# A change to a kernel

A Trainium2 kernel in raw Bass. Each change is traced through the code before it is run; then its result is given, and at the end why.

## The inputs

From the reference program:

~~~python
kernel_name = 'mk_seq_postln_d1_jaxref_r4_20d2d7'
~~~

The reference program's inputs, by name, type and shape:

~~~text
L0_attn_x: float32 [16, 512, 512]
L0_attn_W_to_kv: float32 [128, 512]
L0_attn_W_compress: float32 [64, 128]
L0_attn_ln_gamma: float32 [64]
L0_attn_ln_beta: float32 [64]
L0_attn_W_q_comp: float32 [64, 64]
L0_attn_W_kv_comp: float32 [128, 64]
L0_attn_W_comp2lat: float32 [128, 64]
L0_attn_W_out_res: float32 [512, 128]
L0_attn_b_out_res: float32 [512]
L0_ffn_gate_w: float32 [64, 512]
L0_ffn_w_gate: float32 [64, 512, 256]
L0_ffn_w_up: float32 [64, 512, 256]
L0_ffn_w_down: float32 [64, 256, 512]
~~~

## The kernel

This version passes the check below. Parts that the changes do not touch are left out, as marked.

~~~python
from contextlib import ExitStack
import concourse.bass as bass
from concourse import mybir
F32 = mybir.dt.float32
F32R = mybir.dt.float32r
BF16 = mybir.dt.bfloat16
F16 = mybir.dt.float16
I32 = mybir.dt.int32
U32 = mybir.dt.uint32
ALU = mybir.AluOpType
ACT = mybir.ActivationFunctionType
AX = mybir.AxisListType
P = 128
SEQS, SEQ, D = 16, 512, 512
TOKENS = SEQS * SEQ
LAT, DC = 128, 64
E, TOPK, CAP, FF = 64, 8, 256, 256
KD = D // P
KF = FF // P
JT = SEQ // P
PAIRS = SEQS // 2
TILES = 2 * JT
HALVES = CAP // P
BLOCKS = E * HALVES
ROW = D + E
DUMMY = CAP
EPS = 1e-5
LOG_TINY = -104.0
# ... lines 29 to 34 stand in the diff
    table = nc.dram_tensor("token_table", [TOKENS + DUMMY, ROW], F32, kind="Internal").ap()
    total = nc.dram_tensor("running_sum", [TOKENS + DUMMY, D], F32, kind="Internal").ap()
    ctx = ExitStack()
    alone = ExitStack()
    sems = {}
    places = []
    def sb(name, shape, dt=F32):
        return ctx.enter_context(nc.sbuf_tensor(name, shape, dt))
    def sb1(name, shape, dt=F32):
        return alone.enter_context(nc.sbuf_tensor(name, shape, dt))
    def S(name):
        return sems[name]
    def wait(eng, name, per, q, k):
        value = q * per + k
        if isinstance(value, int) and value <= 0:
            return
        eng.wait_ge(S(name), value)
    def wait_apart(eng, *waits):
        for name, per, q, k in waits:
            wait(eng, name, per, q, k)
        if not all(isinstance(q, int) for _, _, q, _ in waits):
            n = len(places)
            places.append(waits[0][0])
            if eng.engine == nc.vector.engine:
                nc.vector.memset(scrap_v[:, n:n + 1], 0.0)
            else:
                nc.gpsimd.tensor_tensor(scrap_p[:, n:n + 1], eps_pow[:, 0:1], eps_pow[:, 0:1], ALU.add
                                        ).then_inc(S("scrap_written"), 1)
    def tile_at(p, m, lag):
        d = m - lag
        return p + d // TILES, d % TILES
    def live(q):
        return not isinstance(q, int) or 0 <= q < PAIRS
    with ctx:
# ... lines 69 to 79 left out
        eps_pow = sb("eps_pow", [P, TILES])
        eps_add = sb("eps_add", [P, TILES])
        scrap_v = sb("scrap_v", [P, 64])
        scrap_p = sb("scrap_p", [P, 64])
        bias_sb = sb("bias_sb", [P, D])
# ... lines 85 to 87 left out
        w_kv_sb = sb("w_kv_sb", [LAT, D])
        w_comp_sb = sb("w_comp_sb", [LAT, DC])
        w_c2l_sb = sb("w_c2l_sb", [LAT, 2 * DC])
        w_sum = sb("w_sum", [LAT, D])
        w_x = sb("w_x", [P, KD, DC + E])
        w_in, gate_sb = w_x[:, :, 0:DC], w_x[:, :, DC:DC + E]
        w_out = sb("w_out", [P, D])
        w_outT = sb("w_outT", [P, KD, P])
        w_out_gate = sb("w_out_gate", [P, E])
        w_in_mean = sb("w_in_mean", [P, KD])
# ... lines 98 to 104 stand in the diff
        ids = sb("ids", [P, BLOCKS])
        ids_t = sb("ids_t", [P, BLOCKS])
        rows_u = sb("rows_u", [P, BLOCKS], U32)
        W_GU, W_DN = KD * 2 * FF, KF * D
# ... lines 109 to 113 left out
        gate_act = x_sb[:, 0, :]
        h_sb = x_sb[:, 1, :]
        ye = x_sb[:, 3:3 + 2 * HALVES, :]
# ... lines 117 to 125 stand in the diff
        c_var = sb1("c_var", [P, TILES])
        c_rstd = sb1("c_rstd", [P, TILES])
        c_norm = sb1("c_norm", [P, TILES, DC])
        chT = sb1("chT", [P, SEQ])
        turned = sb1("turned", [P, 4, SEQ])
        qT = sb1("qT", [P, SEQ])
        kT = sb1("kT", [P, SEQ])
# ... lines 133 to 135 left out
        exp_inv = sb1("exp_inv", [P, TILES])
        probs = sb1("probs", [P, 2, SEQ])
# ... lines 138 to 145 stand in the diff
        y_shift = sb1("y_shift", [P, TILES])
        x_gate_in = sb1("x_gate_in", [P, TILES, E])
# ... lines 148 to 150 left out
        logits = sb1("logits", [P, TILES, E])
        l_max = sb1("l_max", [P, TILES])
        l_cen = sb1("l_cen", [P, TILES, E])
        l_exp = sb1("l_exp", [P, TILES, E])
# ... lines 155 to 183 left out
        h_lo = sb("h_lo", [P, 2, KF * CAP], F32R)
# ... lines 185 to 190 stand in the diff
            "const_loaded", "dummy_stored", "earlier_done", "exp_done", "f_mv_done", "f_rstd_done",
            "f_stats_done", "f_var_done", "final_done", "folded", "gate_centred", "gate_done",
# ... lines 193 to 214 stand in the diff
            return (m % 2) * JT + m // 2
# ... lines 216 to 221 left out
        def rounds(eng, body):
# ... lines 223 to 229 left out
        def after(g, r, n=1):
            return g + (r + n) // 2, (r + n) % 2
        def exists(g):
            return not isinstance(g, int) or 0 <= g <= LAST
        def experts(eng, body):
            body(0)
            body(1)
            with eng.Fori(2, LAST - 1) as g:
# ... lines 238 to 243 stand in the diff
        rowp_t = table[0:TOKENS, D:ROW].rearrange("(q s p) d -> q p s d", s=TILES, p=P)
        sum_t = total[0:TOKENS, :].rearrange("(q s p) d -> q s p d", s=TILES, p=P)
        sum3 = total[0:TOKENS, :].rearrange("(r s p) d -> r p s d", s=FINAL, p=P)
        out3 = out.rearrange("(r s p) d -> r p s d", s=FINAL, p=P)
        @block.sync
        def _(sp):
            def load_x(q, m):
                sp.dma_start(x_sb[:, m, :], x_t[bass.ds(q, 1), slot_of(m), :, :].rearrange("a p d -> p (a d)")
                             ).then_inc(S("x_loaded%d" % m), 16)
# ... lines 253 to 267 left out
            sp.dma_start(w_sum[:, :], w_resT).then_inc(S("w_fold2_loaded"), 16)
            sp.dma_start(w_c2l_sb[:, :], w_c2l).then_inc(S("w_fold2_loaded"), 16)
# ... lines 270 to 278 left out
            sp.dma_start(bias_sb[:, :], bias[0:1, :].to_broadcast([P, D])).then_inc(S("bias_loaded"), 16)
# ... lines 280 to 286 left out
            for h in range(DUMMY // P):
                rows = slice(TOKENS + h * P, TOKENS + (h + 1) * P)
                sp.dma_start(table[rows, 0:D], zeros[:, :]).then_inc(S("dummy_stored"), 16)
                sp.dma_start(table[rows, D:ROW], zeros[:, 0:E]).then_inc(S("dummy_stored"), 16)
                sp.dma_start(total[rows, :], zeros[:, :]).then_inc(S("dummy_stored"), 16)
            def body(p):
                for m in range(TILES):
                    if m == 3 and live(p + 2) and (not isinstance(p, int) or p + 2 >= 1):
                        if not isinstance(p, int) or p + 2 < PAIRS:
                            wait(sp, "compressed", 2, p + 1, 2)
                            load_xT(p + 2)
                    q, t = tile_at(p, m, LAG_X1)
                    if live(q):
                        wait(sp, "x1_done", TILES, q, t + 1)
                        sp.dma_start(row_t[bass.ds(q, 1), slot_of(t), :, 0:D].rearrange("a p d -> p (a d)"),
                                     x1_sb[:, t, :]).then_inc(S("x1_stored%d" % t), 16)
                        sp.dma_start(sum_t[bass.ds(q, 1), slot_of(t), :, :].rearrange("a p d -> p (a d)"),
                                     x1_sb[:, t, :]).then_inc(S("x1_stored%d" % t), 16)
                    q, t = tile_at(p, m, LAG_OUT + 1)
                    if live(q) and (not isinstance(q, int) or q + 1 < PAIRS):
                        wait(sp, "res_done", TILES, q, t + 1)
                        load_x(q + 1, t)
                    if m == 7 and live(p - 1):
                        wait(sp, "probs_done", 1, p - 1, 1)
                        sp.dma_start(rowp_t[bass.ds(p - 1, 1), :, :, :].rearrange("a p s e -> p (a s) e"),
                                     r_probs[:, :, :]).then_inc(S("probs_stored"), 16)
# ... lines 313 to 322 left out
            def next_gu(g, r):
                if exists(g):
                    wait(sp, "gu_hi_done", 2, g, r - 1)
                    wait(sp, "gu_lo_done", 2, g, r - 1)
                    load_gu(g, r)
            def pair(g):
                for r in range(2):
                    next_gu(*after(g, r, 3))
                    if exists(g + 1):
                        wait(sp, "dn_hi_done", 2, g, r + 1)
                        wait(sp, "dn_lo_done", 2, g, r + 1)
                        load_dn(g + 1, r)
            next_gu(1, 0)
# ... lines 336 to 359 stand in the diff
            for k in range(KD):
# ... lines 361 to 390 left out
            def body(p):
                for m in range(TILES):
                    q, t = tile_at(p, m, LAG_PROBS)
                    if live(q):
                        wait(pe, "exp_done", TILES, q, t + 1)
                        wait(pe, "probsT_done", TILES, q, t)
# ... lines 397 to 399 left out
                        last.then_inc(S("probsT_ps"), 1)
                    j, b = m // 2, m % 2
                    if live(p):
                        if m == 0:
                            wait(pe, "qk_ready", 2, p, 2)
# ... lines 405 to 410 left out
                        nc.tensor.matmul(s_ps[:, P * j:n], ident_h[:, :], causal_h[:, :],
                                         start=False, stop=True).then_inc(S("scores_done"), 1)
                    q, t = tile_at(p, m, LAG_OUT)
                    if live(q):
                        part = slice(DC * (t % 2), DC * (t % 2) + DC)
                        wait(pe, "oT_done", TILES, q, t + 1)
# ... lines 417 to 422 left out
                    q3 = p - 2
# ... lines 424 to 445 left out
                    if live(q1):
                        if m <= 2:
# ... lines 448 to 450 left out
                            for s in range(3 * m, min(3 * m + 3, TILES)):
                                if s == JT:
                                    wait(pe, "v_done", 1, q1, 0)
                                at = (s % JT) * (DC + E)
# ... lines 455 to 488 left out
                    if live(q):
# ... lines 490 to 500 left out
                        last.then_inc(S("o_ps"), 1)
            rounds(pe, body)
            def tokens_in(g, r):
                wait(pe, "gathered%d" % r, 32, g, 32)
                for i in range(2):
                    wait(pe, "xg_lo_done", 4, g, 2 * r + i - 1)
                    for kk in range(2):
                        for h in range(HALVES):
                            k = 2 * i + kk
                            at = CAP * kk + P * h
# ... lines 511 to 513 left out
            def up(g, r):
                wait(pe, "gu_hi_done", 2, g, r + 1)
                wait(pe, "gu_lo_done", 2, g, r + 1)
                wait(pe, "xg_lo_done", 4, g, 2 * r + 2)
                wait(pe, "h_done", 2, g, r - 1)
                for u in range(2):
                    for f in range(KF):
                        for k in range(KD):
                            at = 2 * FF * k + FF * u + P * f
# ... lines 523 to 526 left out
                    last.then_inc(S("up_ps"), 1)
            def down(g, r):
                wait(pe, "dn_hi_done", 2, g, r + 1)
                wait(pe, "dn_lo_done", 2, g, r + 1)
                wait(pe, "h_lo_done", 2, g, r + 1)
                for h in range(HALVES):
                    wait(pe, "y_read%d" % h, 2, g, r)
                    for f in range(KF):
                        at = CAP * f + P * h
# ... lines 536 to 552 left out
        def _(dve):
            nc.vector.memset(proj[:, :, :], 0.0).then_inc(S("proj_zero"), 1)
            nc.vector.memset(zeros[:, :], 0.0).then_inc(S("zeros_ready"), 1)
            nc.vector.memset(earlier[:, :], 0.0).then_inc(S("earlier_done"), 1)
            nc.vector.memset(ids[:, :], 0.0)
# ... lines 558 to 563 stand in the diff
            nc.vector.reduce_sum(w_in_mean[:, :], w_in_ps, AX.X).then_inc(S("w_in_sum"), 1)
            dve.wait_ge(S("w_in_sum"), 1)
            for k in range(KD):
                last = nc.vector.tensor_scalar(w_in[:, k, :], w_in_mean[:, k:k + 1].to_broadcast([P, DC]), -1.0 / DC,
                                               None, ALU.mult)
# ... lines 569 to 571 left out
            dve.wait_ge(S("w_fold2_loaded"), 32)
# ... lines 573 to 593 left out
            def body(p):
                for m in range(TILES):
                    if live(p):
                        wait(dve, "scores_done", TILES, p, m + 1)
# ... lines 598 to 600 left out
                    q, t = tile_at(p, m, LAG_PROBS)
# ... lines 602 to 604 left out
                    q, t = tile_at(p, m, LAG_OUT)
                    if live(q):
                        wait(dve, "out_ps", TILES, q, t + 1)
# ... lines 608 to 619 stand in the diff
                            wait(dve, "c_sq_done", 2, q1, 2)
                            nc.vector.reduce_sum(c_ssq[:, :], c_sq[:, :, :], AX.X).then_inc(S("c_ssq_done"), 1)
                            wait(dve, "c_ssq_done", 1, q1, 1)
                            wait(dve, "c_rstd_done", 1, q1, 0)
                            nc.vector.tensor_scalar(c_var[:, :], c_ssq[:, :], 1.0 / DC, EPS, ALU.mult, ALU.add
                                                    ).then_inc(S("c_var_done"), 1)
                        if m in (5, 6):
                            for i in (2 * (m - 5), 2 * (m - 5) + 1):
                                wait(dve, "proj_ps", 4, q1, i + 1)
                                wait(dve, "qk_ready", 2, q1, 0)
                                nc.vector.tensor_mul(turned[:, i, :], bank[1 - i % 2][:, :], rope_sb[:, i, :]
                                                     ).then_inc(S("turned_done"), 1)
                    q3 = p - 2
                    if live(q3):
                        if m == 0:
                            wait(dve, "pos_ps", 1, q3, 1)
                            wait(dve, "slot_done", 1, q3, 0)
# ... lines 637 to 643 left out
                            wait(dve, "choice_sum", 1, q3, 1)
                            nc.vector.tensor_add(earlier[:, :], earlier[:, :], c_choice[:, :]).then_inc(S("earlier_done"), 1)
                        if m == 1:
                            wait_apart(dve, ("slot_done", 1, q3, 1))
# ... lines 648 to 650 left out
                            wait(dve, "slot8_done", 1, q3, 1)
                            nc.vector.tensor_scalar(slot_i[:, :, :], slot8[:, :, :], -1.0, None, ALU.add
                                                    ).then_inc(S("slot_i_done"), 1)
                            wait(dve, "slot_i_done", 1, q3, 1)
# ... lines 655 to 657 left out
                            wait(dve, "split_done", 1, q3, 1)
                            nc.vector.tensor_copy(block_h[:, :, :], block_i[:, :, :])
                            nc.vector.tensor_copy(place_h[:, :, :], place_i[:, :, :]).then_inc(S("split_f_done"), 1)
                        if 2 <= m <= 5:
                            c = m - 2
                            if c == 0:
                                wait(dve, "split_f_done", 1, q3, 1)
                            if c >= 2:
                                wait(dve, "hot_used", 4, q3, c - 1)
# ... lines 667 to 673 left out
                    if m == 3 and live(q1):
# ... lines 675 to 677 left out
                        for b in range(2):
                            last = nc.vector.tensor_mul(of_seq(c_norm, b), wide(b)[:, :, 0:DC],
                                                        of_seq(c_rstd, b)[:, :, None].to_broadcast([P, JT, DC]))
                        last.then_inc(S("c_norm_done"), 1)
                    q3 = p - 1
# ... lines 683 to 693 stand in the diff
                            wait(dve, "l_exp_done", 1, q3, 1)
                            nc.vector.reduce_sum(l_sum[:, :], l_exp[:, :, :], AX.X).then_inc(S("l_sum_done"), 1)
                            wait(dve, "l_sum_done", 1, q3, 1)
                            wait(dve, "probs_done", 1, q3, 0)
                            nc.vector.reciprocal(l_inv[:, :], l_sum[:, :]).then_inc(S("l_inv_done"), 1)
                            for s in range(TILES):
                                last = nc.vector.max(top8[:, s, :], l_cen[:, s, :])
                            last.then_inc(S("top8_done"), 1)
                        if m == 7:
                            if isinstance(q3, int) and q3 == 0:
                                dve.wait_ge(S("dummy_stored"), 16 * 3 * (DUMMY // P))
                            wait_apart(dve, ("top8_done", 1, q3, 1))
# ... lines 706 to 708 left out
                            wait(dve, "l_left_done", 1, q3, 1)
                            wait(dve, "pos_ps", 1, q3, 0)
                            nc.vector.tensor_scalar(chosen[:, :, :], l_left[:, :, :], 0.5 * TAKEN, None, ALU.is_lt
                                                    ).then_inc(S("chosen_done"), 1)
                            wait(dve, "chosen_done", 1, q3, 1)
# ... lines 714 to 731 left out
            nc.vector.tensor_scalar(rows_u[:, :], ids_t[:, :], -1.0, None, ALU.add).then_inc(S("rows_step"), 1)
# ... lines 733 to 739 left out
            def tokens_lo(g, r):
                for i in range(2):
                    wait(dve, "xgT_ps", 4, g, 2 * r + i + 1)
                    wait(dve, "xg_hi_done", 4, g, 2 * r + i + 1)
                    wait(dve, "up_ps", 4, g, 2 * r - 2)
# ... lines 745 to 776 left out
            def product(g, r):
                wait(dve, "gate_done", 2, g, r + 1)
                wait(dve, "up_ps", 4, g, 2 * r + 2)
                wait(dve, "h_lo_done", 2, g, r)
                nc.vector.tensor_mul(h_sb, gate_act, bank[3 + 4 * r][:, :]).then_inc(S("h_done"), 1)
            def scale(g, r):
# ... lines 783 to 796 left out
            def pair(g):
                for r in range(2):
# ... lines 799 to 806 left out
                    if exists(g - 1):
                        scale(g - 1, r)
# ... lines 809 to 814 left out
            h_split(LAST, 1)
# ... lines 816 to 840 stand in the diff
                for m in range(TILES):
                    q, t = tile_at(p, m, LAG_PROBS)
                    if live(q):
                        wait(act, "probsT_ps", TILES, q, t + 1)
                        wait(act, "o_ps", TILES, q, t - 1)
                        n = P * (t // 2 + 1)
                        nc.scalar.copy(probsT[:, t % 2, 0:n], bank[4][:, 0:n]).then_inc(S("probsT_done"), 1)
                    if live(p):
                        wait(act, "max_done", TILES, p, m + 1)
                        wait(act, "probsT_ps", TILES, p, m - 1)
                        wait(act, "inv_done", TILES, p, m - 7)
                        n = P * (m // 2 + 1)
                        nc.scalar.activation(probs[:, m % 2, 0:n], bank[2 + m % 2][:, 0:n], ACT.Exp,
                                             bias=neg_max[:, m:m + 1], accum_out=exp_sum[:, m:m + 1]
                                             ).then_inc(S("exp_done"), 1)
                    q, t = tile_at(p, m, LAG_OUT)
                    if live(q):
# ... lines 858 to 860 left out
                        nc.scalar.activation(o_gate[:, slot_of(t), :], bank[5][:, 2 * P:2 * P + E], ACT.Copy,
                                             scale=exp_inv[:, t:t + 1]).then_inc(S("logits_done"), 1)
# ... lines 863 to 868 left out
                    if 3 <= m <= 6 and live(p - 2):
                        c = m - 3
                        wait(act, "hot_ones", 4, p - 2, c + 1)
                        for s in (2 * c, 2 * c + 1):
                            at = (s % 2) * (TOPK // 2)
# ... lines 874 to 887 stand in the diff
                    q, t = tile_at(p, m, LAG_PROBS)
                    if live(q):
                        wait(act, "o_ps", TILES, q, t + 1)
                        wait(act, "logits_ps", TILES, q, t - 1)
                        part = slice(DC * (t % 2), DC * (t % 2) + DC)
                        nc.scalar.copy(oT[part, :], bank[5][part, P * (t % 2):P * (t % 2 + 1)]
                                       ).then_inc(S("oT_done"), 1)
                    if m == 0 and live(p):
                        wait(act, "v_ps", 1, p, 1)
                        wait(act, "o_ps", TILES, p, 0)
                        nc.scalar.copy(v_sb[:, :, :].rearrange("p j c -> p (j c)"), bank[1][:, :]
                                       ).then_inc(S("v_done"), 1)
                    if m in (1, 2) and live(p + 1):
                        wait(act, "compressed", 2, p + 1, m)
                        wait(act, "c_ssq_done", 1, p + 1, 0)
                        nc.scalar.activation(of_seq(c_sq, m - 1), wide(m - 1)[:, :, 0:DC], ACT.Square
                                             ).then_inc(S("c_sq_done"), 1)
                    if m == 4 and live(p + 1):
                        wait(act, "chT_ps", 1, p + 1, 1)
# ... lines 907 to 912 stand in the diff
                for i in range(2):
                    wait(act, "xgT_ps", 4, g, 2 * r + i + 1)
                    wait(act, "up_ps", 4, g, 2 * r - 2)
                    nc.scalar.copy(xgT_hi[:, r, 2 * i:2 * i + 2, :].rearrange("p k c -> p (k c)"), bank[i][:, :]
                                   ).then_inc(S("xg_hi_done"), 1)
            def gu_split(g, r):
                wait(act, "gu_loaded%d" % r, 16, g, 16)
                wait(act, "up_ps", 4, g, 2 * r - 2)
                nc.scalar.copy(gu_hi[:, r, :], w_gu[:, r, :]).then_inc(S("gu_hi_done"), 1)
            def dn_split(g, r):
                wait(act, "dn_loaded%d" % r, 16, g, 16)
                wait(act, "y_done", 4, g, 2 * r - 2)
                nc.scalar.copy(dn_hi[:, r, :], w_dn[:, r, :]).then_inc(S("dn_hi_done"), 1)
# ... lines 926 to 929 left out
            def gate(g, r):
                wait(act, "up_ps", 4, g, 2 * r + 1)
                wait(act, "h_done", 2, g, r)
                nc.scalar.activation(gate_act, bank[2 + 4 * r][:, :], ACT.Silu).then_inc(S("gate_done"), 1)
            def scale(g, r):
# ... lines 935 to 937 left out
                nc.scalar.activation(ye[:, HALVES * r, :], bank[4][:, :], ACT.Copy,
                                     scale=w_slot[:, HALVES * r:HALVES * r + 1]).then_inc(S("y_read0"), 1)
# ... lines 940 to 943 left out
            def pair(g):
                for r in range(2):
# ... lines 946 to 949 left out
                    if exists(g - 1):
                        scale(g - 1, r)
# ... lines 952 to 955 left out
            experts(act, pair)
# ... lines 957 to 962 stand in the diff
            pool.wait_ge(S("started"), 1)
            pool.wait_ge(S("folded"), 1)
            nc.gpsimd.memset(scrap_p[:, :], 0.0).then_inc(S("scrap_written"), 1)
            def body(p):
                for m in range(TILES):
                    if m == 0 and live(p - 2):
                        wait(pool, "slot_sum", 1, p - 2, 1)
# ... lines 970 to 975 stand in the diff
                            wait(pool, "logits_scaled", 1, p - 1, 0)
                            nc.gpsimd.tensor_tensor(l_raw[:, :, :], o_gate[:, :, :], x_gate[:, :, :], ALU.add
                                                    ).then_inc(S("l_raw_done"), 1)
                        if live(p):
                            wait(pool, "x_gate_read", 2, p, 2)
                            wait(pool, "l_raw_done", 1, p, 0)
                            nc.gpsimd.tensor_tensor(x_gate[:, :, :], x_gate_in[:, :, :],
                                                    bias_gate[:, None, :].to_broadcast([P, TILES, E]), ALU.add
                                                    ).then_inc(S("x_gate_done"), 1)
                        if live(p - 1):
                            wait(pool, "l_raw_done", 1, p - 1, 1)
                            wait(pool, "l_cen_done", 1, p - 1, 0)
# ... lines 988 to 1016 stand in the diff
                        nc.gpsimd.tensor_tensor(c_rstd[:, :], c_var[:, :], eps_pow[:, :], ALU.pow
                                                ).then_inc(S("c_rstd_done"), 1)
                    if m == 6 and live(p - 1):
                        wait(pool, "l_inv_done", 1, p - 1, 1)
                        wait(pool, "probs_stored", 16, p - 1, 0)
# ... lines 1022 to 1031 stand in the diff
                wait_apart(pool, ("rows_ready", 2, g, r + 1), ("xgT_ps", 4, g, 2 * r - 2),
                           ("w_new_done", 2, g, r - 1))
                for h in range(HALVES):
                    nc.gpsimd.indirect_dma_start(
                        xg[:, HALVES * r + h, :], None, table[:, :],
                        bass.IndirectOffsetOnAxis(rows_get[:, HALVES * r + h:HALVES * r + h + 1], 0),
                        bounds_check=TOKENS + DUMMY - 1).then_inc(S("gathered%d" % r), 16)
            def scatter(g, r):
                wait_apart(pool, ("added%d" % (1 - r), 32, g, 32 * r), ("y_read0", 2, g, r + 1),
                           ("y_read1", 2, g, r + 1))
                for h in range(HALVES):
                    nc.gpsimd.indirect_dma_start(
# ... lines 1044 to 1046 left out
                        bounds_check=TOKENS + DUMMY - 1, compute_op=ALU.add).then_inc(S("added%d" % r), 16)
            pool.wait_ge(S("dummy_stored"), 16 * 3 * (DUMMY // P))
            pool.wait_ge(S("probs_stored"), 16 * PAIRS)
            for m in range(TILES):
                pool.wait_ge(S("x1_stored%d" % m), 32 * PAIRS)
            for n in range(3):
                gather(*after(0, 0, n))
            def pair(g):
                if not isinstance(g, int):
# ... lines 1056 to 1059 left out
                    if exists(g - 1):
                        scatter(g - 1, r)
# ... lines 1062 to 1074 stand in the diff
    inv = (f(1.0) / f(10000.0) ** (np.arange(0, DC, 2, dtype=f) / f(DC))).astype(f)
    angle = np.arange(SEQ, dtype=f)[:, None] * inv[None, :]
    cos, sin = np.cos(angle).astype(f).T, np.sin(angle).astype(f).T
    cos, sin = np.concatenate([cos, cos]), np.concatenate([-sin, sin])
    scale = f(DC ** -0.5)
    rope = np.stack([np.concatenate([a, a]) for a in (cos * scale, sin * scale, cos, sin)]).astype(f)
# ... lines 1081 to 1127 left out
~~~

## The check

Each version is built for the chip and then run in the instruction-level simulator with its race detector on. The run must end, and the outputs must be finite and agree with the reference within bounds. A version can fail by a data race, a semaphore race, a deadlock, NaN or inf, wrong values, a read of memory that it has not written, or a refusal by the build. The simulator fills memory that was never written with NaN and refuses most reads of bytes that still belong to an earlier tile.

## Change 1, to the kernel above

~~~diff
--- before.py
+++ after.py
@@ -29,6 +29,7 @@
 TAKEN = -1e30
 LAG_PROBS = 1
 LAG_OUT = 2
+LAG_VAR = 3
 LAG_X1 = 4
 def attention_router_moe(nc, xT, x, w_kv, w_compT, gamma, beta, w_proj, w_c2l, w_resT, bias, bias_col, gateT,
                          w_experts, rope, const, out):
@@ -98,7 +99,9 @@
         bias_cols = sb("bias_cols", [P, KD])
         bias_rep = sb("bias_rep", [P, KD, P])
         bias_gate = sb("bias_gate", [P, E])
-        minus_one = sb("minus_one", [P, 1])
+        minus_one = sb("minus_one", [P, 4])
+        inv_d = sb("inv_d", [P, 1])
+        neg_inv_d = sb("neg_inv_d", [P, 1])
         x_sb = sb("x_sb", [P, TILES, D])
         x1_sb = sb("x1_sb", [P, TILES, D])
         id_part = sb("id_part", [P, BLOCKS])
@@ -117,9 +120,11 @@
         w_new = sb("w_new", [P, 2 * HALVES])
         w_slot = sb("w_slot", [P, 2 * HALVES])
         f_stats = sb("f_stats", [P, 4, 6])
-        f_mv = sb("f_mv", [P, 4, 2])
+        f_mv = sb("f_mv", [P, 2, 4, 2])
         f_var = sb("f_var", [P, 4])
-        f_rstd = sb("f_rstd", [P, 4])
+        f_negmean = sb("f_negmean", [P, 4])
+        f_rstd = sb("f_rstd", [P, 2, 4])
+        f_shift = sb("f_shift", [P, 2, 4])
         xT_sb = sb1("xT_sb", [P, KD, TILES * P])
         c_sq = sb1("c_sq", [P, TILES, DC])
         c_ssq = sb1("c_ssq", [P, TILES])
@@ -138,8 +143,9 @@
         probsT = sb1("probsT", [P, 2, SEQ])
         oT = sb1("oT", [P, P])
         y_sb = sb1("y_sb", [P, 4, D])
-        y_stats = sb1("y_stats", [P, 2, 6])
-        y_mv = sb1("y_mv", [P, TILES, 2])
+        y_sum = sb1("y_sum", [P, TILES])
+        y_ssq = sb1("y_ssq", [P, TILES])
+        y_meansq = sb1("y_meansq", [P, 2])
         y_var = sb1("y_var", [P, 2])
         y_negmean = sb1("y_negmean", [P, 2])
         y_rstd = sb1("y_rstd", [P, TILES])
@@ -185,6 +191,7 @@
         bank = [ctx.enter_context(nc.psum_tensor(f"bank{i}", [P, 512], F32)) for i in range(8)]
         FINAL = 4
         ROUNDS3 = TOKENS // (FINAL * P)
+        RING = 4
         for name in (
             "bias_gate_ps", "bias_loaded", "c_norm_done", "c_rstd_done", "c_sq_done", "c_ssq_done",
             "c_var_done", "chT_done", "chT_ps", "choice_sum", "chosen_done", "compressed", "const_done",
@@ -193,22 +200,25 @@
             "gate_loaded", "gate_sum_ps", "h_done", "hot_done", "hot_ones", "hot_used", "id_part_done",
             "ids_done", "inv_done", "l_cen_done", "l_exp_done", "l_inv_done", "l_left_done", "l_max_done",
             "l_raw_done", "l_ready", "l_sum_done", "logits_done", "logits_ps", "logits_scaled", "max_done",
-            "mv_done", "oT_done", "o_ps", "out_ps", "pos_ps", "probsT_done", "probsT_ps",
+            "mean_done", "ssq_done", "meansq_done", "oT_done", "o_ps", "out_ps", "pos_ps", "probsT_done", "probsT_ps",
             "probs_done", "probs_stored", "proj_ps", "proj_zero", "qk_ready", "res_done", "route_loaded",
             "rows_ready", "rows_step", "rstd_done", "scores_done", "scrap_written", "shift_done",
             "slot8_done", "slot_done", "slot_i_done", "slot_sum", "split_done", "split_f_done", "started",
-            "stats_done", "top8_done", "turned_done", "up_ps", "v_done", "v_ps", "w_fold2_loaded",
+            "top8_done", "turned_done", "up_ps", "v_done", "v_ps", "w_fold2_loaded",
             "w_fold_loaded", "w_in_done", "w_in_ps", "w_in_shift", "w_in_sum", "w_new_done", "w_outT_done",
             "w_outT_ps", "w_out_done", "w_out_gate_ps", "w_out_ps", "w_slot_done", "w_sum_done", "x1_done",
             "xT_loaded", "x_gate_done", "x_gate_read", "xb_done", "xgT_done1",
             "xgT_ps", "y_done", "y_read0", "y_read1", "y_var_done", "zeros_ready", "gu_loaded0",
-            "gu_loaded1", "dn_loaded0", "dn_loaded1", "sum_loaded0", "sum_loaded1", "out_stored0",
-            "out_stored1", "gathered0", "gathered1", "added0", "added1", "gu_hi_done", "gu_lo_done", "dn_hi_done",
+            "gu_loaded1", "dn_loaded0", "dn_loaded1", "f_shift_done",
+            "gathered0", "gathered1", "added0", "added1", "gu_hi_done", "gu_lo_done", "dn_hi_done",
             "dn_lo_done", "xg_hi_done", "xg_lo_done", "h_hi_done", "h_lo_done",
         ):
             sems[name] = ctx.enter_context(nc.semaphore(name))
         for m in range(TILES):
             for name in ("x_loaded%d" % m, "x1_stored%d" % m):
+                sems[name] = ctx.enter_context(nc.semaphore(name))
+        for i in range(RING):
+            for name in ("sum_loaded%d" % i, "out_stored%d" % i):
                 sems[name] = ctx.enter_context(nc.semaphore(name))
         block = ctx.enter_context(nc.Block())
         def slot_of(m):
@@ -238,6 +248,13 @@
                 body(g)
             body(LAST - 1)
             body(LAST)
+        def final_buf(i):
+            return (x_sb, x1_sb)[i // 2][:, FINAL * (i % 2):FINAL * (i % 2 + 1), :]
+        def final_rounds(eng, body):
+            body(0)
+            with eng.Fori(1, ROUNDS3 // RING - 1) as g:
+                body(g)
+            body(ROUNDS3 // RING - 1)
         x_t = x.rearrange("(q s p) d -> q s p d", s=TILES, p=P)
         xT_t = xT.rearrange("q p n -> q p n")
         row_t = table[0:TOKENS, :].rearrange("(q s p) d -> q s p d", s=TILES, p=P)
@@ -336,24 +353,24 @@
             experts(sp, pair)
             for r in range(2):
                 wait(sp, "added%d" % r, 32, E // 2, 0)
-            def load_sum(n, r):
-                sp.dma_start(x_sb[:, FINAL * r:FINAL * (r + 1), :],
-                             sum3[bass.ds(n, 1), :, :, :].rearrange("a p s d -> p (a s) d")
-                             ).then_inc(S("sum_loaded%d" % r), 16)
-            def store_out(g, r):
-                wait(sp, "final_done", 2, g, r + 1)
-                sp.dma_start(out3[bass.ds(g * 2 + r, 1), :, :, :].rearrange("a p s d -> p (a s) d"),
-                             x1_sb[:, FINAL * r:FINAL * (r + 1), :]).then_inc(S("out_stored%d" % r), 16)
-            for r in range(2):
-                load_sum(r, r)
-            with sp.Fori(0, ROUNDS3 // 2 - 1) as g:
-                for r in range(2):
-                    store_out(g, r)
-                    load_sum(g * 2 + (r + 2), r)
-            for r in range(2):
-                store_out(ROUNDS3 // 2 - 1, r)
-            for r in range(2):
-                sp.wait_ge(S("out_stored%d" % r), 16 * (ROUNDS3 // 2))
+            def load_sum(g, i):
+                wait(sp, "out_stored%d" % i, 16, g, 0)
+                sp.dma_start(final_buf(i), sum3[bass.ds(g * RING + i, 1), :, :, :].rearrange("a p s d -> p (a s) d")
+                             ).then_inc(S("sum_loaded%d" % i), 16)
+            def store_out(g, i):
+                wait(sp, "final_done", RING, g, i + 1)
+                sp.dma_start(out3[bass.ds(g * RING + i, 1), :, :, :].rearrange("a p s d -> p (a s) d"),
+                             final_buf(i)).then_inc(S("out_stored%d" % i), 16)
+            def final(g):
+                for i in range(RING):
+                    store_out(g, i)
+                    if not (isinstance(g, int) and g * RING + i + 2 >= ROUNDS3):
+                        load_sum(g + (i + 2) // RING, (i + 2) % RING)
+            load_sum(0, 0)
+            load_sum(0, 1)
+            final_rounds(sp, final)
+            for i in range(RING):
+                sp.wait_ge(S("out_stored%d" % i), 16 * (ROUNDS3 // RING))
         @block.tensor
         def _(pe):
             pe.wait_ge(S("w_fold_loaded"), 32)
@@ -558,6 +575,8 @@
             nc.vector.memset(pair_base[:, :], 0.0)
             nc.vector.memset(eps_add[:, :], EPS)
             nc.vector.memset(minus_one[:, :], -1.0)
+            nc.vector.memset(inv_d[:, :], 1.0 / D)
+            nc.vector.memset(neg_inv_d[:, :], -1.0 / D)
             nc.vector.memset(eps_pow[:, :], -0.5).then_inc(S("started"), 1)
             dve.wait_ge(S("w_in_ps"), 1)
             w_in_ps = bank[0][:, 0:KD * DC].rearrange("p (k c) -> p k c", c=DC)
@@ -608,12 +627,10 @@
                         wait(dve, "xb_done", TILES, q, t + 1)
                         wait(dve, "x1_done", TILES, q, t - 3)
                         wait(dve, "inv_done", TILES, q, t + 1)
+                        wait(dve, "mean_done", TILES, q, t - 7)
                         nc.vector.scalar_tensor_tensor(y_sb[:, t % 4, :], bank[6][:, :], exp_inv[:, t:t + 1],
-                                                       x_sb[:, t, :], ALU.mult, ALU.add).then_inc(S("res_done"), 1)
-                        wait(dve, "res_done", TILES, q, t + 1)
-                        nc.vector.bn_stats(y_stats[:, t % 2, :], y_sb[:, t % 4, :]).then_inc(S("stats_done"), 1)
-                        wait_apart(dve, ("stats_done", TILES, q, t + 1))
-                        nc.vector.bn_aggr(y_mv[:, t, :], y_stats[:, t % 2, :]).then_inc(S("mv_done"), 1)
+                                                       x_sb[:, t, :], ALU.mult, ALU.add,
+                                                       accum_out=y_sum[:, t:t + 1]).then_inc(S("res_done"), 1)
                     q1 = p + 1
                     if live(q1):
                         if m == 3:
@@ -683,11 +700,9 @@
                     if live(q3):
                         if m == 4:
                             wait(dve, "logits_scaled", 1, q3, 1)
+                            wait(dve, "l_cen_done", 1, q3, 0)
                             nc.vector.reduce_max(l_max[:, :], logits[:, :, :], AX.X).then_inc(S("l_max_done"), 1)
-                            wait(dve, "l_max_done", 1, q3, 1)
-                            wait(dve, "l_exp_done", 1, q3, 0)
-                            nc.vector.tensor_sub(l_cen[:, :, :], logits[:, :, :],
-                                                 l_max[:, :, None].to_broadcast([P, TILES, E])).then_inc(S("l_cen_done"), 1)
+                        if m == 5:
                             wait(dve, "l_cen_done", 1, q3, 1)
                             nc.vector.tensor_scalar_max(l_cen[:, :, :], l_cen[:, :, :], LOG_TINY).then_inc(S("l_ready"), 1)
                         if m == 6:
@@ -816,25 +831,16 @@
             for r in range(2):
                 scale(LAST, r)
             def final(g):
-                for r in range(2):
-                    buf = x_sb[:, FINAL * r:FINAL * (r + 1), :]
-                    wait(dve, "sum_loaded%d" % r, 16, g, 16)
-                    wait(dve, "out_stored%d" % r, 16, g, 0)
+                for i in range(RING):
+                    wait(dve, "sum_loaded%d" % i, 16, g, 16)
                     for s in range(FINAL):
-                        last = nc.vector.bn_stats(f_stats[:, s, :], buf[:, s, :])
+                        last = nc.vector.bn_stats(f_stats[:, s, :], final_buf(i)[:, s, :])
                     last.then_inc(S("f_stats_done"), 1)
-                    wait_apart(dve, ("f_stats_done", 2, g, r + 1))
+                    wait_apart(dve, ("f_stats_done", RING, g, i + 1), ("f_shift_done", RING, g, i - 1))
                     for s in range(FINAL):
-                        last = nc.vector.bn_aggr(f_mv[:, s, :], f_stats[:, s, :])
+                        last = nc.vector.bn_aggr(f_mv[:, i % 2, s, :], f_stats[:, s, :])
                     last.then_inc(S("f_mv_done"), 1)
-                    wait(dve, "f_rstd_done", 2, g, r + 1)
-                    for s in range(FINAL):
-                        last = nc.vector.tensor_scalar(x1_sb[:, FINAL * r + s, :], buf[:, s, :], f_mv[:, s, 0:1],
-                                                f_rstd[:, s:s + 1], ALU.subtract, ALU.mult)
-                    last.then_inc(S("final_done"), 1)
-            final(0)
-            with dve.Fori(1, ROUNDS3 // 2) as g:
-                final(g)
+            final_rounds(dve, final)
         @block.scalar
         def _(act):
             def body(p):
@@ -874,14 +880,17 @@
                             part = hot_block[:, c % 2, at:at + TOPK // 2, :, :].rearrange("p h n w -> p (h n w)")
                             last = nc.scalar.activation(part, part, ACT.Copy, scale=local_id[:, s:s + 1])
                         last.then_inc(S("hot_done"), 1)
-                    if m == 5 and live(p - 1):
-                        wait(act, "l_ready", 1, p - 1, 1)
-                        wait(act, "probs_done", 1, p - 1, 0)
-                        nc.scalar.activation(l_exp[:, :, :], l_cen[:, :, :], ACT.Exp).then_inc(S("l_exp_done"), 1)
+                    q, t = tile_at(p, m, LAG_VAR)
+                    if live(q):
+                        wait(act, "mean_done", TILES, q, t + 1)
+                        wait(act, "meansq_done", TILES, q, t - 7)
+                        wait(act, "x1_stored%d" % t, 32, q, 0)
+                        nc.scalar.activation(x1_sb[:, t, :], y_sb[:, t % 4, :], ACT.Square,
+                                             bias=y_negmean[:, t % 2:t % 2 + 1],
+                                             accum_out=y_ssq[:, t:t + 1]).then_inc(S("ssq_done"), 1)
                     q, t = tile_at(p, m, LAG_X1)
                     if live(q):
                         wait(act, "shift_done", TILES, q, t + 1)
-                        wait(act, "x1_stored%d" % t, 32, q, 0)
                         nc.scalar.activation(x1_sb[:, t, :], y_sb[:, t % 4, :], ACT.Identity,
                                              bias=y_shift[:, slot_of(t):slot_of(t) + 1],
                                              scale=y_rstd[:, slot_of(t):slot_of(t) + 1]).then_inc(S("x1_done"), 1)
@@ -907,6 +916,10 @@
                         wait(act, "v_ps", 1, p + 1, 0)
                         nc.scalar.activation(chT[:, :], bank[0][:, :], ACT.Identity, bias=beta_sb[:, :],
                                              scale=gamma_sb[:, :]).then_inc(S("chT_done"), 1)
+                    if m == 5 and live(p - 1):
+                        wait(act, "l_ready", 1, p - 1, 1)
+                        wait(act, "probs_done", 1, p - 1, 0)
+                        nc.scalar.activation(l_exp[:, :, :], l_cen[:, :, :], ACT.Exp).then_inc(S("l_exp_done"), 1)
             act.wait_ge(S("const_loaded"), 16 * 9)
             rounds(act, body)
             def tokens_hi(g, r):
@@ -957,6 +970,14 @@
             h_split(LAST, 1)
             for r in range(2):
                 scale(LAST, r)
+            def final(g):
+                for i in range(RING):
+                    wait(act, "f_shift_done", RING, g, i + 1)
+                    for s in range(FINAL):
+                        last = nc.scalar.activation(final_buf(i)[:, s, :], final_buf(i)[:, s, :], ACT.Identity,
+                                                    bias=f_shift[:, i % 2, s:s + 1], scale=f_rstd[:, i % 2, s:s + 1])
+                    last.then_inc(S("final_done"), 1)
+            final_rounds(act, final)
         @block.gpsimd
         def _(pool):
             pool.wait_ge(S("bias_loaded"), 16)
@@ -970,6 +991,38 @@
                         wait(pool, "slot8_done", 1, p - 2, 0)
                         nc.gpsimd.tensor_tensor(slot[:, :, :], slot_at[:, :, :], fits[:, :, :], ALU.mult
                                                 ).then_inc(S("slot_done"), 1)
+                    if m == 7 and live(p + 1):
+                        wait(pool, "scores_done", TILES, p, TILES)
+                        wait(pool, "turned_done", 4, p + 1, 4)
+                        nc.gpsimd.tensor_tensor(qT[:, :], turned[:, 0, :], turned[:, 1, :], ALU.add
+                                                ).then_inc(S("qk_ready"), 1)
+                        nc.gpsimd.tensor_tensor(kT[:, :], turned[:, 2, :], turned[:, 3, :], ALU.add
+                                                ).then_inc(S("qk_ready"), 1)
+                    q, t = tile_at(p, m, LAG_OUT)
+                    if live(q):
+                        wait(pool, "res_done", TILES, q, t + 1)
+                        wait(pool, "ssq_done", TILES, q, t - 1)
+                        wait(pool, "shift_done", TILES, q, t - 1)
+                        nc.gpsimd.tensor_tensor(y_negmean[:, t % 2:t % 2 + 1], y_sum[:, t:t + 1], neg_inv_d[:, :],
+                                                ALU.mult).then_inc(S("mean_done"), 1)
+                    q, t = tile_at(p, m, LAG_VAR)
+                    if live(q):
+                        at = slot_of(t)
+                        wait(pool, "ssq_done", TILES, q, t + 1)
+                        nc.gpsimd.tensor_tensor(y_meansq[:, t % 2:t % 2 + 1], y_ssq[:, t:t + 1], inv_d[:, :], ALU.mult
+                                                ).then_inc(S("meansq_done"), 1)
+                        wait(pool, "meansq_done", TILES, q, t + 1)
+                        nc.gpsimd.tensor_tensor(y_var[:, t % 2:t % 2 + 1], y_meansq[:, t % 2:t % 2 + 1],
+                                                eps_add[:, 0:1], ALU.add).then_inc(S("y_var_done"), 1)
+                        wait(pool, "y_var_done", TILES, q, t + 1)
+                        wait(pool, "x1_done", TILES, q, t - 7)
+                        wait(pool, "logits_scaled", 1, q, 0)
+                        nc.gpsimd.tensor_tensor(y_rstd[:, at:at + 1], y_var[:, t % 2:t % 2 + 1], eps_pow[:, 0:1], ALU.pow
+                                                ).then_inc(S("rstd_done"), 1)
+                        wait(pool, "rstd_done", TILES, q, t + 1)
+                        wait(pool, "mean_done", TILES, q, t + 1)
+                        nc.gpsimd.tensor_tensor(y_shift[:, at:at + 1], y_negmean[:, t % 2:t % 2 + 1],
+                                                y_rstd[:, at:at + 1], ALU.mult).then_inc(S("shift_done"), 1)
                     if m == 2:
                         if live(p - 1):
                             wait(pool, "logits_done", TILES, p - 1, TILES)
@@ -988,29 +1041,12 @@
                             nc.gpsimd.tensor_tensor(logits[:, :, :], l_raw[:, :, :],
                                                     y_rstd[:, :, None].to_broadcast([P, TILES, E]), ALU.mult
                                                     ).then_inc(S("logits_scaled"), 1)
-                    if m == 7 and live(p + 1):
-                        wait(pool, "scores_done", TILES, p, TILES)
-                        wait(pool, "turned_done", 4, p + 1, 4)
-                        nc.gpsimd.tensor_tensor(qT[:, :], turned[:, 0, :], turned[:, 1, :], ALU.add
-                                                ).then_inc(S("qk_ready"), 1)
-                        nc.gpsimd.tensor_tensor(kT[:, :], turned[:, 2, :], turned[:, 3, :], ALU.add
-                                                ).then_inc(S("qk_ready"), 1)
-                    q, t = tile_at(p, m, LAG_OUT)
-                    if live(q):
-                        at = slot_of(t)
-                        wait(pool, "mv_done", TILES, q, t + 1)
-                        wait(pool, "shift_done", TILES, q, t - 1)
-                        nc.gpsimd.tensor_tensor(y_var[:, t % 2:t % 2 + 1], y_mv[:, t, 1:2], eps_add[:, 0:1], ALU.add)
-                        nc.gpsimd.tensor_tensor(y_negmean[:, t % 2:t % 2 + 1], y_mv[:, t, 0:1], minus_one[:, :], ALU.mult
-                                                ).then_inc(S("y_var_done"), 1)
-                        wait(pool, "y_var_done", TILES, q, t + 1)
-                        wait(pool, "x1_done", TILES, q, t - 7)
-                        wait(pool, "logits_scaled", 1, q, 0)
-                        nc.gpsimd.tensor_tensor(y_rstd[:, at:at + 1], y_var[:, t % 2:t % 2 + 1], eps_pow[:, 0:1], ALU.pow
-                                                ).then_inc(S("rstd_done"), 1)
-                        wait(pool, "rstd_done", TILES, q, t + 1)
-                        nc.gpsimd.tensor_tensor(y_shift[:, at:at + 1], y_negmean[:, t % 2:t % 2 + 1],
-                                                y_rstd[:, at:at + 1], ALU.mult).then_inc(S("shift_done"), 1)
+                    if m == 4 and live(p - 1):
+                        wait(pool, "l_max_done", 1, p - 1, 1)
+                        wait(pool, "l_exp_done", 1, p - 1, 0)
+                        nc.gpsimd.tensor_tensor(l_cen[:, :, :], logits[:, :, :],
+                                                l_max[:, :, None].to_broadcast([P, TILES, E]), ALU.subtract
+                                                ).then_inc(S("l_cen_done"), 1)
                     if m == 3 and live(p + 1):
                         wait(pool, "c_var_done", 1, p + 1, 1)
                         wait(pool, "c_norm_done", 1, p + 1, 0)
@@ -1022,10 +1058,9 @@
                         nc.gpsimd.tensor_tensor(r_probs[:, :, :], l_exp[:, :, :],
                                                 l_inv[:, :, None].to_broadcast([P, TILES, E]), ALU.mult
                                                 ).then_inc(S("probs_done"), 1)
-                    q, t = tile_at(p, m, LAG_OUT - 1)
-                    if live(q):
-                        wait(pool, "x_loaded%d" % t, 16, q, 16)
-                        nc.gpsimd.tensor_tensor(x_sb[:, t, :], x_sb[:, t, :], bias_sb[:, :], ALU.add
+                    if live(p):
+                        wait(pool, "x_loaded%d" % m, 16, p, 16)
+                        nc.gpsimd.tensor_tensor(x_sb[:, m, :], x_sb[:, m, :], bias_sb[:, :], ALU.add
                                                 ).then_inc(S("xb_done"), 1)
             rounds(pool, body)
             def gather(g, r):
@@ -1062,13 +1097,21 @@
             experts(pool, pair)
             for r in range(2):
                 scatter(LAST, r)
-            with pool.Fori(0, ROUNDS3 // 2) as g:
-                for r in range(2):
-                    wait(pool, "f_mv_done", 2, g, r + 1)
-                    nc.gpsimd.tensor_tensor(f_var[:, :], f_mv[:, :, 1], eps_add[:, 0:FINAL], ALU.add).then_inc(S("f_var_done"), 1)
-                    pool.wait_ge(S("f_var_done"), g * 2 + (r + 1))
-                    nc.gpsimd.tensor_tensor(f_rstd[:, :], f_var[:, :], eps_pow[:, 0:FINAL], ALU.pow
+            def final(g):
+                for i in range(RING):
+                    b = i % 2
+                    wait(pool, "f_mv_done", RING, g, i + 1)
+                    nc.gpsimd.tensor_tensor(f_negmean[:, :], f_mv[:, b, :, 0], minus_one[:, :], ALU.mult)
+                    nc.gpsimd.tensor_tensor(f_var[:, :], f_mv[:, b, :, 1], eps_add[:, 0:FINAL], ALU.add
+                                            ).then_inc(S("f_var_done"), 1)
+                    wait(pool, "f_var_done", RING, g, i + 1)
+                    wait(pool, "final_done", RING, g, i - 1)
+                    nc.gpsimd.tensor_tensor(f_rstd[:, b, :], f_var[:, :], eps_pow[:, 0:FINAL], ALU.pow
                                             ).then_inc(S("f_rstd_done"), 1)
+                    wait(pool, "f_rstd_done", RING, g, i + 1)
+                    nc.gpsimd.tensor_tensor(f_shift[:, b, :], f_negmean[:, :], f_rstd[:, b, :], ALU.mult
+                                            ).then_inc(S("f_shift_done"), 1)
+            final_rounds(pool, final)
 def constants():
     import numpy as np
     f = np.float32
~~~

### Trace

1. Hunks in order.
- Constants: `LAG_VAR = 3`. `minus_one` becomes [P,4]; `inv_d` and `neg_inv_d` are new.
- Buffers: `f_mv` and `f_rstd` get two slots; `f_negmean`, `f_shift`, `y_sum`, `y_ssq` and `y_meansq` are new; `y_stats` and `y_mv` go.
- Semaphores: `mean_done`, `ssq_done`, `meansq_done` and `f_shift_done` are new, and the `sum_loaded` and `out_stored` families have four members.
- `final_buf` and `final_rounds` are new, with a ring of four on SP.
- DVE: new memsets; the residual op gets `accum_out=y_sum`; bn_stats and bn_aggr go from the token loop; the `l_cen` subtraction leaves DVE; `l_ready` moves to m=5; the final part keeps only the statistics.
- ACT: a Square at `LAG_VAR` writes `x1_sb` and `y_ssq`; `l_exp` moves to the end of the step; a final normalisation is added.
- Pool: the qT/kT block moves up; the mean block (`LAG_OUT`) and variance block (`LAG_VAR`) stand before the `m == 2` block; `l_cen` is added at m=4; the bias add takes tile m of p; the final part is new.

2. Constants and operands. `inv_d`, `neg_inv_d` and `minus_one` are memset on DVE before the op that increments `started`, for which Pool waits. Pool operands are all SBUF with equal shapes: `f_mv[:, b, :, 0]` is [P,4] against `minus_one` [P,4]. The residual op has one PSUM tensor input, `bank[6]`, so the one-PSUM-input rule holds. Square with a bias computes (y + negmean)², and its accumulator sums along the free dimension. Growth is a few hundred bytes at most.

3. Slots of the new statistics. `y_sum[:, t]` is rewritten after `wait(dve, "mean_done", TILES, q, t - 7)`: for q=1, t=0 that is 1, so the mean of tile (0,0) has been read. `y_ssq` has the same guard through `meansq_done`. `y_negmean[t % 2]` at q=0, t=2 waits `ssq_done` >= 1 and `shift_done` >= 1, so both readers of tile 0 are finished. `y_sb[t % 4]` waits `x1_done` t-3, which covers tile t-4. Square writes `x1_sb[t]` after `x1_stored` reaches 32q, and Identity follows through `shift_done`, which itself follows `ssq_done`. These are ordered.

4. `l_cen` on Pool. Could it overwrite data that DVE's top-8 still reads? It waits `l_max_done` of the new round, which DVE signals after the earlier round's maxima on its strict FIFO queue. `l_exp_done` p-1 covers ACT's read. `logits` is rewritten after `l_cen_done`, and `l_max` waits for it too. Closed.

5. Final ring. ROUNDS3 = 8192/512 = 16, so g = 0, then 1 and 2, then 3. At g=0, i=0 the load is (0,2) with no wait; at i=2 it is (1,0), waiting `out_stored0` >= 16, and store (0,0) has been issued. At g=2, i=3 it is (3,1), waiting 48. At g=3 the loads stop at i=2. Final waits are 64 on each of four semaphores, and four stores each give 64. `f_rstd[b]` for round n waits `final_done` n-1, which covers round n-2; `f_mv[b]` does the same through `f_shift_done`. `f_stats` and `f_negmean` are rewritten behind a same-engine reader. DVE's strict FIFO and each Pool core working its own partitions in order keep the reader first.

6. Bias add moved one step earlier. Pool at (p, m) waits `x_loaded m` >= 16p+16. SP issues that load at lag 3 of the tile in p-1, five steps before. No loop there.

7. The moved Pool blocks need a cycle test at the round boundary. Take p=1, m=2. Pool first does the mean for `tile_at(1, 2, 2)` = (1,0), waiting `res_done` >= 9. Then the variance for `tile_at(1, 2, 3)`: d = -1, hence q=0, t=7, so `wait(pool, "ssq_done", TILES, q, t + 1)` asks for 8. Only after that does it reach the `m == 2` block, where `l_raw` for p-1 = 0 reads all of `o_gate[:, :, :]` and makes the first increment of `l_raw_done`.

8. Who gives `ssq_done` its eighth increment? ACT's Square for tile (0,7), in ACT's step p=1, m=2. In that step the order is: `probsT` copy, exp, the `LAG_OUT` block, then `LAG_VAR`. The `LAG_OUT` tile is (1,0), and the block writes `o_gate[:, slot_of(t), :]` with slot_of(0) = 0. Is that write allowed before `l_raw` of round 0 has read slot 0?

9. `o_gate` has one set of eight slots: it is added whole to `x_gate`, whose shape is [P, TILES, E], and its slot index has no p parity. So ACT's write for (1,0) overwrites what `l_raw` of round 0 reads. The waits of that write are in left-out lines 858 to 860. Whatever they name, one of two things holds. Either the write is ordered after `l_raw` of round 0, or it is free to run first. The version before passed a race detector with the same write and the same read, so an order must be there. Every event that follows `l_raw` comes after Pool's `m == 2` block of p=1.

10. With that order the cycle is closed. ACT's `o_gate` write for (1,0) needs `l_raw` of round 0. Pool's `l_raw` stands behind `ssq_done` >= 8. That increment comes from the Square that ACT issues after the `o_gate` write. ACT's waits block its in-order stream, so the Square cannot pass it. Before the change, Pool's `m == 2` block was ahead of the `LAG_OUT` block and its `l_raw` waited only `logits_done` of round 0, eight increments that ACT finishes at m=1. That made it free.

11. Could `ssq_done` reach 8 earlier? Increments come one per tile: ACT steps m=3 to 7 of p=0 give tiles 0 to 4, and p=1 steps m=0, 1 give tiles 5 and 6. The total is 7 when ACT stops. Pool waits for 8. DVE, PE and SP then run out of work behind them.

12. Other boundaries. Step m=3 `c_rstd` sits behind `ssq_done` of (p,0); ACT reaches that Square without DVE's tail of step 3. At m=4, `l_cen` needs `l_max_done` from DVE step 4, which needs `logits_scaled` of Pool step 2. Neither adds a cycle.

13. Weighing. The lag slots, the ring and `l_cen` are ordered. The fault is the Pool/ACT cycle at p=1, m=2, certain on every schedule if the unseen wait guards `o_gate`. Were it absent, that place would be a race on `o_gate` instead, which the earlier pass speaks against. The forecast is a hang in the second round of the attention part.

Verdict before the run: it deadlocks (chance of passing: 8 in 100).

### Result

The version deadlocked.

~~~text
DeadlockException: Deadlock detected!
simulate(): machine quiescent with 16 timeline(s) still parked — deadlock:
  Core 0: ACT waits for PL, PL waits for ACT.
  The program has branches, so an instruction said to be still to come may never run.
  Core 0: ACT is stuck at I-4766 (Activation, kernel.py:867): l_raw_done (Sem139) is 0 and must be >= 1. PL I-6074 (TensorTensor, kernel.py:1030) would add 1, but comes 5 instructions after I-6065, where PL is stuck; 4 more instructions would add to it.
  Core 0: PL is stuck at I-6065 (TensorTensor, kernel.py:1012): ssq_done (Sem147) is 7 and must be >= 8. ACT I-4768 (Activation, kernel.py:888) would add 1, but comes 1 instruction after I-4766, where ACT is stuck; 3
~~~

## Trying a fix

Steps 7 to 10 found it: ACT I-4766 wants `l_raw_done` 1; PL I-6065 wants `ssq_done` 8 and has 7. The message is cut. The repair must issue `l_raw` before the variance block, yet keep `logits` after it, because `logits` reads `y_rstd` of tile 7.

~~~diff
--- before.py
+++ after.py
@@ -999,4 +999,16 @@
                         nc.gpsimd.tensor_tensor(kT[:, :], turned[:, 2, :], turned[:, 3, :], ALU.add
                                                 ).then_inc(S("qk_ready"), 1)
+                    if m == 2:
+                        if live(p - 1):
+                            wait(pool, "logits_done", TILES, p - 1, TILES)
+                            wait(pool, "logits_scaled", 1, p - 1, 0)
+                            nc.gpsimd.tensor_tensor(l_raw[:, :, :], o_gate[:, :, :], x_gate[:, :, :], ALU.add
+                                                    ).then_inc(S("l_raw_done"), 1)
+                        if live(p):
+                            wait(pool, "x_gate_read", 2, p, 2)
+                            wait(pool, "l_raw_done", 1, p, 0)
+                            nc.gpsimd.tensor_tensor(x_gate[:, :, :], x_gate_in[:, :, :],
+                                                    bias_gate[:, None, :].to_broadcast([P, TILES, E]), ALU.add
+                                                    ).then_inc(S("x_gate_done"), 1)
                     q, t = tile_at(p, m, LAG_OUT)
                     if live(q):
@@ -1025,15 +1037,4 @@
                                                 y_rstd[:, at:at + 1], ALU.mult).then_inc(S("shift_done"), 1)
                     if m == 2:
-                        if live(p - 1):
-                            wait(pool, "logits_done", TILES, p - 1, TILES)
-                            wait(pool, "logits_scaled", 1, p - 1, 0)
-                            nc.gpsimd.tensor_tensor(l_raw[:, :, :], o_gate[:, :, :], x_gate[:, :, :], ALU.add
-                                                    ).then_inc(S("l_raw_done"), 1)
-                        if live(p):
-                            wait(pool, "x_gate_read", 2, p, 2)
-                            wait(pool, "l_raw_done", 1, p, 0)
-                            nc.gpsimd.tensor_tensor(x_gate[:, :, :], x_gate_in[:, :, :],
-                                                    bias_gate[:, None, :].to_broadcast([P, TILES, E]), ALU.add
-                                                    ).then_inc(S("x_gate_done"), 1)
                         if live(p - 1):
                             wait(pool, "l_raw_done", 1, p - 1, 1)
~~~

At p=1, m=2 `l_raw` now needs only `logits_done` 8, which ACT reaches in step m=1. ACT can then write `o_gate` and issue the eighth Square, and Pool finishes `y_rstd` before `logits`. No count or buffer changes. The remaining risk is a second fault behind the hang, in the final ring or in a left-out wait; the printed orders show none, so a pass is likely. Chance of passing: 84 in 100.

The patched version failed with a data race.

~~~text
RaceCondition: Single-core race (core 0)
WRITE(f_stats) without proper synchronization with prior op READ(f_stats) which is DVE instruction #1408, but this WRITE is only synchronized with DVE instructions through #1407.
Prior Instruction I-4442 : DVE BNStatsAggregate wait:S[f_stats_done]>=1 out=[dt.float32@f_mv_set:[[16, 128], [1, 2]]] in=[dt.float32@f_stats_set:[[24, 128], [1, 6]]] 
Current Instruction I-4447 : DVE BNStats wait:S[sum_loaded1]>=16 out=[dt.float32@f_stats_set:[[24, 128], [1, 6]]] in=[dt.float32@x_sb_set+2048:[[4096, 128], [1, 512]]] 
~~~

### A second try, on top of the first

The first fault is gone: the run reached the final ring, where a second fault shows that the hang had hidden. The message says that I-4447, a `bn_stats` waiting only `sum_loaded1` >= 16, writes `f_stats` while DVE is synchronized through #1407, and that the reader, I-4442, is #1408. Formerly DVE waited `f_rstd_done` between that `bn_aggr` and the next statistics. The change moved the normalisation to ACT and dropped the wait; `f_stats` kept one slot, so step 5 was wrong to rely on FIFO order. The repair has to make round n's statistics wait for `f_mv_done` n. Pool has the same slip: `f_negmean` is rewritten with only `f_mv_done` n+1 waited, which reaches back to `f_shift_done` n-1 and leaves the last `f_shift` read uncovered. A wait for `f_shift_done` n closes it.

~~~diff
--- before.py
+++ after.py
@@ -834,4 +834,5 @@
                 for i in range(RING):
                     wait(dve, "sum_loaded%d" % i, 16, g, 16)
+                    wait(dve, "f_mv_done", RING, g, i)
                     for s in range(FINAL):
                         last = nc.vector.bn_stats(f_stats[:, s, :], final_buf(i)[:, s, :])
@@ -1103,4 +1104,5 @@
                     b = i % 2
                     wait(pool, "f_mv_done", RING, g, i + 1)
+                    wait(pool, "f_shift_done", RING, g, i)
                     nc.gpsimd.tensor_tensor(f_negmean[:, :], f_mv[:, b, :, 0], minus_one[:, :], ALU.mult)
                     nc.gpsimd.tensor_tensor(f_var[:, :], f_mv[:, b, :, 1], eps_add[:, 0:FINAL], ALU.add
~~~

Each new wait names increments that its own engine issued in the round before, so neither can close a cycle, and at g=0, i=0 both are skipped. `f_var` is covered by `f_rstd_done`, and the two-slot tiles by `final_done` and `f_shift_done`. The remaining risk is a third fault later in the ring, at the reuse of the `x1_sb` buffers, or a value error; the printed waits order those reuses, so a pass is likely. Chance of passing: 86 in 100.

The patched version passed the check.

The pass confirms the one move and the two waits together; the patched version was not run on a chip. The `f_negmean` wait was never tested alone, so the runs do not show whether the check would refuse the version without it. The patch cures both faults. It adds order to the changed version: the mean of (p,0) follows `l_raw`, and each round's statistics follow the previous `bn_aggr`. The first try's "the printed orders show none" was false: the printed ring reused `f_stats` with no wait for its reader.

## Why change 1 failed

Each engine's stream stops at its own wait, so an increment issued behind that wait cannot release it; the code and the message give this rule. Before the change the `m == 2` block stood ahead of the `LAG_OUT` block, so `l_raw` waited for no later work of ACT.

The second fault has its own rule, from the race message: off TensorE, queue order on one engine does not by itself count an earlier compute instruction as complete when a later one rewrites what it reads. A compute instruction that rewrites a buffer's slot has to follow a wait or an explicit drain that covers, directly or through other waits, the last reader of that slot. Before the change the DVE wait on `f_rstd_done` gave `f_stats` that order, and the change removed it with the normalisation.

A chip would hang on the first fault too (not run), since the Trainium skill's "Debugging Trainium Hangs" lists unsatisfiable semaphore waits as a cause of kernel hangs.

The trace in hindsight. The forecast was right, and by the true cause. Steps 7 to 11 decided it.

Steps 8 to 10 rested on left-out waits of the `o_gate` write. The message settles that doubt: the wait is on `l_raw_done`, so the race held open in step 13 is excluded.

Step 5 closed two buffers on too little: "keep the reader first" for `f_stats` and `f_negmean` takes queue order for completion order. The deadlock hid this. Once it was cured, the next run reported the race on `f_stats`, so step 13's "The lag slots, the ring and `l_cen` are ordered" did not hold for the ring. `f_negmean` was reported by no run; the patched version orders it as well.

To carry over. When a block with a new wait on another engine is placed ahead of an existing block, check whether that other engine must first get past a wait that the existing block releases, directly or through further engines. With lagged tiles, check the round boundary too. When a change removes a wait, check each buffer whose reuse that wait had ordered, also on the same engine.
